# A change to a kernel

A Trainium2 kernel in raw Bass. Each change is traced through the code before it is run; then its result is given, and at the end why.

## The inputs

From the reference program:

~~~python
kernel_name = 'mk_decoder_preln_d1_seqx_r4_c10cc1'
~~~

The reference program's inputs, by name, type and shape:

~~~text
x: float32 [2, 512, 1024]
pos_BxS: int32 [2, 512]
ctx_1024: float32 [2, 1024, 256]
L0_attn_q_weight: float32 [1024, 1024]
L0_attn_q_scale: float32 [1024]
L0_attn_k_weight: float32 [256, 1024]
L0_attn_k_scale: float32 [256]
L0_attn_v_weight: float32 [256, 1024]
L0_attn_v_scale: float32 [256]
L0_attn_o_weight: float32 [1024, 1024]
L0_attn_o_scale: float32 [1024]
L0_xattn_attn_read_w: float32 [256, 3, 4]
L0_xattn_attn_read_g: float32 [768]
L0_xattn_attn_read_b: float32 [768]
L0_xattn_qkv_w: float32 [3, 256, 256]
L0_xattn_attn_wod_w: float32 [264, 256]
L0_xattn_attn_wab_w: float32 [112, 256]
L0_xattn_attn_wab_b: float32 [112]
L0_xattn_attn_du_w: float32 [256, 8]
L0_xattn_attn_du_b: float32 [256]
L0_xattn_mlp_read_w: float32 [256, 2, 4]
L0_xattn_mlp_read_g: float32 [512]
L0_xattn_mlp_read_b: float32 [512]
L0_xattn_mlp_wod_w: float32 [264, 1024]
L0_xattn_mlp_wab_w: float32 [112, 1024]
L0_xattn_mlp_wab_b: float32 [112]
L0_xattn_mlp_du_w: float32 [256, 8]
L0_xattn_mlp_du_b: float32 [256]
L0_ffn_gate: float32 [8, 16]
L0_ffn_kernel: float32 [1024, 1024]
L0_ffn_bias: float32 [1024]
L0_ffn_lora_A: float32 [16, 32, 1024]
L0_ffn_lora_B: float32 [16, 1024, 32]
L0_ffn_lora_A_shared: float32 [32, 1024]
L0_ffn_lora_B_shared: float32 [1024, 32]
~~~

## The kernel

This version passes the check below. Parts that the changes do not touch are left out, as marked.

~~~python
from contextlib import ExitStack
import numpy as np
import concourse.bass as bass
from concourse import mybir
F32 = mybir.dt.float32
F32R = mybir.dt.float32r
F16 = mybir.dt.float16
BF16 = mybir.dt.bfloat16
I32 = mybir.dt.int32
ALU = mybir.AluOpType
ACT = mybir.ActivationFunctionType
AX_X = mybir.AxisListType.X
ds = bass.ds
P = 128
B, S, D = 2, 512, 1024
T = B * S
NT = T // P
KC = D // P
QT = S // P
# ... lines 20 to 23 left out
QKV = D + 2 * KVD
A_SCALE = float(1.0 / np.sqrt(A_HD))
A_MAX = 3 * A_HD
A_ROWS = A_MAX + 2
# ... lines 28 to 34 stand in the diff
V_GAIN = 4.0
H, C, RH = 256, 4, 16
HS, DR, M = H // RH, 8, 1024
X_NH = 16
X_HD = H // X_NH
HALF = X_HD // 2
HC = P // C
NQ = 4
X_QUADS = X_NH // NQ
XI = X_QUADS * B
X_MAX = 3 * X_HD
X_ROWS = X_MAX + 2
X_LEAD = 12
X_SCORE_TILES = [(j + 2 * half, qt) for j in range(2) for half, qt in ((0, 0), (1, 3), (0, 3), (1, 0), (0, 1), (1, 2), (0, 2), (1, 1))]
X_PROB_TILES = [(kt, j + 2 * half) for kts in ((0, 3), (1, 2)) for j in range(2) for half, kt in ((1, kts[0]), (0, kts[1]), (1, kts[1]), (0, kts[0]))]
X_SCALE = float(1.0 / np.sqrt(X_HD))
N_A = (C - 1) * RH
N_AB = 2 * N_A + RH
N_Z = H + N_A
N_W = H + N_AB + DR
# ... lines 55 to 79 left out
def build_program(nc, d, out):
    ctx = ExitStack()
    with ctx:
        def sb(name, shape, dt=F32):
            return ctx.enter_context(nc.sbuf_tensor(name, shape, dt))
# ... lines 85 to 88 left out
        psum = ctx.enter_context(nc.psum_tensor("psum", [P, 8, 512], F32))
        cols = sb("cols", [P, N_COLS])
        rows = sb("rows", [P, N_ROWS])
        ident = sb("ident", [P, P])
        minus_half = sb("minus_half", [P, 4])
# ... lines 94 to 98 left out
        trig = sb("trig", [P, 3, NT, HALF])
# ... lines 100 to 105 left out
        x1 = region_x[:, :].rearrange("p (t n) -> p t n", t=NT)
        attT_hi, attT_lo = (region_a[:, n * KC * T // 2:(n + 1) * KC * T // 2].bitcast(F16).rearrange("p (i s) -> p i s", s=S) for n in range(2))
        o_in_hi, o_in_lo = (x.rearrange("p (c b) s -> p c (b s)", b=B) for x in (attT_hi, attT_lo))
        kern = region_a[:, :].bitcast(F16).rearrange("p (w c n) -> p w c n", w=2, c=KC)
# ... lines 110 to 117 left out
        x_in = region_p[:, 0:2 * D].rearrange("p (u n) -> p u n", u=2)
# ... lines 119 to 123 left out
        ang = region_p[:, _o:_o + NT * HALF].rearrange("p (t f) -> p t f", f=HALF)
        _o += NT * HALF
        trig_n, trig_r = (region_p[:, _o + n * 2 * NT * HALF:_o + (n + 1) * 2 * NT * HALF].rearrange("p (k t f) -> p k t f", k=2, f=HALF)
                          for n in range(2))
        ops = sb("ops", [P, 2 * XI * 2 * S], F16)
        qa_op = [ops[:, u * A_REP * S:(u + 1) * A_REP * S].rearrange("p (j n) -> p j n", j=A_REP) for u in range(OPS)]
        k_ops = ops[:, OPS * A_REP * S:OPS * (A_REP + 1) * S]
        k_op = [k_ops[:, u * S:(u + 1) * S] for u in range(OPS)]
        hi_st = sb("hi_st", [P, S], F16)
        lo_st = sb("lo_st", [P, S], F16)
# ... lines 134 to 139 stand in the diff
        mv = sb("mv", [P, 2, 2])
        ve = sb("ve", [P, 2, 1])
        rstd = sb("rstd", [P, 2, 1])
        v_all = sb("v_all", [P, NT, KVD])
        v_heads = v_all[:].rearrange("p a b -> p (a b)").rearrange("p (g t e) -> p g t e", g=A_KV, e=A_HD)
        v_steps = v_all[:].rearrange("p a b -> p (a b)").rearrange("p (i n) -> p i n", n=QT * A_HD)
        v_g = sb("v_g", [P, 3, QT, A_HD])
        mean_w = v_g[:].rearrange("p b t e -> p (b t e)")[:, 0:P]
        m_neg = sb("m_neg", [P, 3, 16])
# ... lines 149 to 154 stand in the diff
        wqkv = region_w[:, _o:_o + 6 * H].rearrange("p (s n) -> p s n", s=6)
        lora_bt = region_w[:, _o:_o + D]
        lora_at = region_w[:, _o + D:_o + D + KC * R2].bitcast(F16).rearrange("p (c w r) -> p c w r", c=KC, w=2)
        y0 = region_p[:, 2 * D:3 * D]
        h_st = region_p[:, 3 * D:4 * D]
        yn = sb("yn", [P, 3 * H])
        hT = v_all[:].rearrange("p t n -> p (t n)")[:, 0:D].rearrange("p (c n) -> p c n", c=KC)
        pair_sum = region_p[:, :].rearrange("p (b j n) -> p b j n", b=2, j=A_REP)
        prob_x = [region_p[:, 0:NQ * S], region_p[:, NQ * S:NQ * (2 * S - P)], region_w[:, 0:NQ * 2 * P], region_p[:, NQ * (2 * S - P):]]
        prob_x = [prob_x[k].rearrange("p (j n) -> p j n", j=NQ) for k in range(QT)]
        xo_sb = [v_all[:].rearrange("p t n -> p (t n)")[:, n * S:(n + 1) * S] for n in range(2)]
# ... lines 166 to 169 left out
        ynT = sb("ynT", [P, 6, P])
        den_inv, den_sel, spread = ynT[:, 0, :], ynT[:, 1, :].rearrange("p (k e) -> p k e", k=QT), ynT[:, 2:, :]
        x_mask = v_g[:].rearrange("p b t e -> p (b t e)")[:, 0:S // 2].bitcast(BF16)
        x_masked = [c_o[:, 0:S], c_o[:, S:2 * S], region_w[:, NQ * 2 * P:3 * S]]
        rot = yn[:, 0:2 * H]
        rope_a = yn[:, 2 * H:3 * H]
        mvs = sb("mvs", [P, 2 * NT])
        ves = sb("ves", [P, 1])
        rstds = sb("rstds", [P, NT])
        st3 = sb("st3", [P, 3, 2, 6])
        mv3 = sb("mv3", [P, 3, 2])
        ve3 = sb("ve3", [P, 3])
        rs3 = sb("rs3", [P, 3])
# ... lines 183 to 195 left out
        with nc.sbuf_tensor("sign_o_all", [P, KC, D], F16) as sign_o:
# ... lines 197 to 199 left out
        qx_op, kx_op = ([ops[:, (n * XI + u) * 2 * S:(n * XI + u + 1) * 2 * S].rearrange("p (j n) -> p j n", j=2) for u in range(XI)] for n in range(2))
        write1 = region_s[:, 0:2 * N_W].rearrange("p (k n) -> p k n", k=2)
        write2 = region_s[:, 2 * N_W:10 * N_W].rearrange("p (k n) -> p k n", k=KC)
# ... lines 203 to 205 left out
        lora_as = ynT[:].rearrange("p c n -> p (c n)")[:, 0:KC * RANK].rearrange("p (c r) -> p c r", c=KC)
        w_st = region_w[:, 3 * S:4 * S]
        w_hi, w_lo = (region_w[:, 4 * S + n * S // 2:4 * S + (n + 1) * S // 2].bitcast(F16) for n in range(2))
        lora_a = kv_in.rearrange("p c n -> p (c n)").rearrange("p (k n) -> p k n", k=R4)
        lora_b = ops[:, 0:R4 * 2 * D].bitcast(F32).rearrange("p (k n) -> p k n", k=R4)
        gate, gate_s = (region_w[:, 2 * D + n * NT * R8:2 * D + (n + 1) * NT * R8] for n in range(2))
        a_hi, a_lo = (region_p[:, n * D:(n + 1) * D].bitcast(F16).rearrange("p (b c r) -> p b c r", b=NT, c=KC) for n in range(2))
        b_eff = ops[:, OPS * A_REP * S:OPS * A_REP * S + 4 * D].bitcast(F32).rearrange("p (m n) -> p m n", m=2)
        def wait_apart(eng, *waits):
            waits = [(semaphore, eng.to_reg(value)) for semaphore, value in waits]
            eng.wait_ge(s_const, 48)
            for semaphore, value in waits:
# ... lines 218 to 223 stand in the diff
        def wait_weights(eng, c, o=False):
            eng.wait_ge(w_loaded[c % 2], 16 * (c // 2 + 1) + (0 if c % 2 else 32) + (64 if o else 0))
        def run_rounds(eng, round_):
            round_(0, 0, True, False, False, False)
            round_(1, 1, True, True, False, False)
            round_(2, 0, True, True, True, False)
            with eng.Fori(0, (NT - 4) // 2) as it:
                for u in (1, 0):
                    round_(it * 2 + 4 - u, u, True, True, True, True)
# ... lines 233 to 235 left out
        a_scr = scratch("a_scr", [2, NT, P, KC * RANK], F16)
        kern_scr = scratch("kern_scr", [2, P, 2 * KC, S], F16)
# ... lines 238 to 245 left out
        x_slot = [sem(f"x_slot{u}_loaded") for u in range(4)]
        w_loaded = [sem(f"w_loaded{u}") for u in range(2)]
        signs_done, abs_summed = sem("signs_done"), sem("abs_summed")
        made = sem("constants_made")
# ... lines 250 to 264 left out
        o_copied, den_rec, att_ready, att_hi_ready, att_lo_ready = sem("o_copied"), sem("den_rec"), sem("att_ready"), sem("att_hi_ready"), sem("att_lo_ready")
        lora_loaded, lora_mm, lora_ready, lora_stored = sem("lora_loaded"), sem("lora_mm"), sem("lora_ready"), sem("lora_stored")
        xw_loaded = sem("xw_loaded")
        op_mm, y0_ready, x1_ready = sem("op_mm"), sem("y0_ready"), sem("x1_ready")
        l_step, l_rstd, h_ready = sem("l_step"), sem("l_rstd"), sem("h_ready")
        hT_mm, hT_ready, y_mm = sem("hT_mm"), sem("hT_ready"), sem("y_mm")
        y_step, y_rstd, yn_ready = sem("y_step"), sem("y_rstd"), sem("yn_ready")
        ynT_mm, ynT_ready, qkv_mm = sem("ynT_mm"), sem("ynT_ready"), sem("qkv_mm")
        rope_step, vx_ready, rT_mm, r_hi, r_lo, qk_stored = (sem(n) for n in (
            "rope_step", "vx_ready", "rT_mm", "r_hi", "r_lo", "qk_stored"))
        xq_loaded = [sem(f"xq_loaded{u}") for u in range(4)]
        xm_loaded = sem("xm_loaded")
        xs_mm, xs_max, xmT_done, xm_hi, xm_lo = sem("xs_mm"), sem("xs_max"), sem("xmT_done"), sem("xm_hi"), sem("xm_lo")
# ... lines 278 to 280 left out
        w2_loaded, kern_loaded, lo_loaded = sem("w2_loaded"), sem("kern_loaded"), sem("lo_loaded")
        y_loaded, yT_ready = [sem(f"y_loaded{u}") for u in range(2)], sem("yT_ready")
        w_moved, w_hi_ready, w_lo_ready = sem("w_moved"), sem("w_hi_ready"), sem("w_lo_ready")
# ... lines 284 to 294 left out
        def _(sp):
            def load_x(i):
                sp.dma_start(x_a[:, i, :], d["x"][i * P:(i + 1) * P, :]).then_inc(x_slot[i % 4], 16)
# ... lines 298 to 375 left out
            sp.sem_inc(st_mm, 48)
# ... lines 377 to 381 left out
            sp.wait_ge(made, 5)
# ... lines 383 to 388 left out
            load_kern(0)
            for i in range(Q_EARLY, NI):
                store_q(i)
                if i == Q_EARLY + 5:
# ... lines 393 to 399 stand in the diff
            def store_kern(i):
                wait_apart(sp, (w_lo_ready, i + 1))
                for n, part in enumerate((w_hi, w_lo)):
                    sp.dma_start(kern_scr[n, :, ds(i, 1), :], part.unsqueeze(1)).then_inc(w_moved, 16)
# ... lines 404 to 411 left out
            for k in range(2, NI - 2):
# ... lines 413 to 416 left out
                if k % 3 == 0:
                    sp.dma_start(ctx_parts[:, k // 3 - 1, :], d["ctx"].rearrange("p w k n -> p (w k) n")[:, k // 3 - 1, :]).then_inc(xw_loaded, 16)
            sp.dma_start(wqkv, d["wqkv"].rearrange("p o k n -> p (o k) n")).then_inc(xw_loaded, 16)
# ... lines 420 to 423 left out
            sp.dma_start(read1, d["read1"]).then_inc(xw_loaded, 16)
            sp.wait_ge(den_done, 2 * NI + 2)
            load_x(0, 0)
            load_x(1, 1)
            load_max(NI - 1)
            store_kern(NI - 1)
            def store_qk(i):
                sp.wait_ge(r_hi, i + 1)
                sp.wait_ge(r_lo, i + 2)
                for side, slots in enumerate(((hi_st, hi_st, lo_st), (hi_st, lo_st, hi_st))):
                    for c, src in enumerate(slots):
                        for m in range(2):
                            at = (2 * side + m) * P
                            sp.dma_start(qk_scr[side, m * 8:(m + 1) * 8, c, :, i * P:(i + 1) * P], src[:, at:at + P]).then_inc(qk_stored, 16)
            def load_heads(i):
                u, b, qd = i % 4, i // X_QUADS, i % X_QUADS
                for side, dst in enumerate((qx_op[i], kx_op[i])):
                    for a in range(2):
# ... lines 442 to 457 stand in the diff
                for r, src in ((X_MAX, m_hi), (X_MAX + 1, m_lo)):
                    sp.dma_start(qx_op[i][r:P:64].rearrange("a j n -> a (j n)"), src[:]).then_inc(xm_loaded, 16)
            def store_y(i):
                u, b, qd = i % 2, i // X_QUADS, i % X_QUADS
                sp.wait_ge(xo_copied, i + 1)
                sp.dma_start(y_scr.rearrange("h e t -> (h e) t")[qd * P:(qd + 1) * P, b * S:(b + 1) * S], xo_sb[u]).then_inc(y_stored[u], 16)
            def by_token(scr, b):
                return scr[:, b * S:(b + 1) * S].rearrange("h (c n) -> h c n", c=P // X_NH)
            def load_sums(b):
                for u in range(2):
                    sp.wait_ge(y_stored[u], 16 * 2 * (b + 1))
                sp.dma_start(x_den[:, b, :], by_token(y_scr[:, X_HD, :], b)).then_inc(xden_moved, 16)
# ... lines 470 to 472 left out
            def load_y(i):
# ... lines 474 to 477 left out
                for k in range(2):
                    sp.dma_start(y_raw[u][:, k, :], y_scr[k * 8:(k + 1) * 8, 0:X_HD, i * P:(i + 1) * P]).then_inc(y_loaded[u], 16)
# ... lines 480 to 517 left out
            sp.sem_inc(f_mm, 1)
# ... lines 519 to 527 left out
                store_out(i)
            sp.wait_ge(out_stored, 16 * NT + 16)
        @block.gpsimd
        def _(pool):
# ... lines 532 to 537 stand in the diff
            def inverse_root(i):
                u = i % 2
                pool.wait_ge(ln_step, 4 * i + 4)
                pool.tensor_tensor(rstd[:, u, :], ve[:, u, :], minus_half[:, 0:1], ALU.pow).then_inc(ln_rstd, 1)
            pool.wait_ge(made, 4)
# ... lines 543 to 546 left out
            pool.memset(k_ops[A_MAX:A_ROWS, :].bitcast(F32), ONES).then_inc(made, 1)
            pool.wait_ge(made, 5)
            def values(i):
                if not (isinstance(i, int) and i < 3):
                    pool.wait_ge(pv_done, 4 * i - 4)
                pool.tensor_copy(v_g[:, i % 3].rearrange("p t e -> p (t e)").unsqueeze(1), v_steps[:, ds(i, 1), :]).then_inc(vg_ready, 1)
            def pair(i, n):
                pool.wait_ge(p_ready, 16 * i + 8 * n + 11)
                pool.wait_ge(den_done, 2 * i + n + 1)
                pool.tensor_tensor(pair_sum[:, n], prob_a[:, 2 * n], prob_a[:, 2 * n + 1], ALU.add).then_inc(pair_ready, 1)
            def split(i):
                pool.wait_ge(att_hi_ready, i + 1)
                pool.tensor_tensor(attT_lo[:, ds(i, 1), :], att.unsqueeze(1), attT_hi[:, ds(i, 1), :], ALU.subtract).then_inc(att_lo_ready, 1)
            def step(k, done=3, last=False):
                if not last:
                    values(k + 1)
                if done > 0:
                    pair(k - 1, 1)
                if done > 1:
# ... lines 566 to 571 stand in the diff
                pool.memset(den_sel[:, n, n * A_HD // QT:(n + 1) * A_HD // QT], 1.0).then_inc(made, 1)
                pool.tensor_copy(spread[:, n, :].rearrange("p (j e) -> p j e", j=A_REP),
                                 ident[:, n * A_HD // QT:P:A_HD].unsqueeze(2).broadcast_to([P, A_REP, A_HD])).then_inc(made, 1)
            pool.sem_inc(att_lo_ready, 1)
            pool.sem_inc(att_ready, 1)
            pool.sem_inc(den_done, 2)
# ... lines 578 to 586 left out
            step(NI - 2)
            step(NI - 1, last=True)
            pair(NI - 1, 1)
# ... lines 590 to 616 stand in the diff
                    pool.wait_ge(xp_ready, 16 * i + n + 1)
                    pool.affine_select(out=prob_x[kt][:, j, 0:P], in_=prob_x[kt][:, j, 0:P], compare_op=ALU.is_ge, fill=0.0, base=0,
                                       pattern=[[1, P]], channel_multiplier=-1).then_inc(xp_masked, 1)
                if i == 3:
# ... lines 621 to 627 stand in the diff
                if i > 0:
                    pool.wait_ge(W["w_mm"][0], i)
                pool.tensor_tensor(yT, y_raw[u], y_inv[u], ALU.mult).then_inc(yT_ready, 1)
            def write(k, i, h):
# ... lines 632 to 634 left out
                pool.tensor_tensor(a3, sp_b[:, 0:H].rearrange("p (s r) -> p s r", s=HS).unsqueeze(3).broadcast_to([P, HS, RH, C - 1]),
                                   sp_b[:, H:].rearrange("p (r c) -> p r c", r=RH).unsqueeze(1).broadcast_to([P, HS, RH, C - 1]),
                                   ALU.mult).then_inc(W["da_ready"][k], 1)
                pool.wait_ge(W["abar_ready"][k], i + 1)
                pool.tensor_tensor(h_a.rearrange("p (s r c) -> p s r c", s=HS, r=RH), h3[:, :, :, 0:C - 1], a3,
                                   ALU.mult).then_inc(W["ha_ready"][k], 1)
            def round_(i, u, first, second, dense, done):
                if first:
# ... lines 643 to 646 left out
                    pool.tensor_tensor(rs3[:, 0:2], ve3[:, 0:2], minus_half[:, 0:2], ALU.pow).then_inc(y2_rstd, 1)
# ... lines 648 to 655 left out
        def _(act):
# ... lines 657 to 743 left out
            def kern_hi(i):
                act.wait_ge(w_moved, 48 * i + 16)
                act.activation(w_hi, w_st, ACT.Copy, scale=F_GAIN).then_inc(w_hi_ready, 1)
            def step(k, done=3, last=False):
                for n in range(16):
# ... lines 749 to 755 left out
                    if n == 9 and not last:
# ... lines 757 to 762 left out
            step(NI - 1, last=True)
            att_hi(NI - 2)
            copy_values(NI - 1)
            att_hi(NI - 1)
# ... lines 767 to 810 stand in the diff
                        act.wait_ge(xpv_done, 2 * i - 1 + n // 8)
                    act.wait_ge(xst_mm, 16 * i + n + 1)
                    act.activation(prob_x[kt][:, j, :], psum[:, 4 + (16 * i + n) % 3, 0:S - kt * P], ACT.Exp, scale=X_SCALE).then_inc(xp_ready, 1)
                    if n == 5 and i > 0:
                        x_copy_out(i - 1)
                    if n == 8 and i + 1 < XI:
                        x_max_hi(i + 1)
            x_copy_out(XI - 1)
            def low_first(i):
                act.wait_ge(W["w_mm"][0], i + 1)
                act.activation(low[0], psum[0:DR, 1, 0:P], ACT.Copy).then_inc(W["low_ready"][0], 1)
            def low_second(i):
                act.wait_ge(W["w_mm"][1], 2 * i + 1)
                act.activation(low_in, psum[:, 2, H + N_AB:N_W], ACT.Copy).then_inc(W["low_ready"][1], 1)
            def low_turned(i):
                act.wait_ge(W["w_mm"][1], 2 * i + 2)
                act.activation(low[1], psum[0:DR, 3, 0:P], ACT.Copy).then_inc(W["low_ready"][1], 1)
# ... lines 828 to 879 left out
        def _(dve):
# ... lines 881 to 1069 left out
            def split_lo(i):
                dve.wait_ge(att_hi_ready, i + 1)
                dve.tensor_tensor(attT_lo[:, i, :], att, attT_hi[:, i, :], ALU.subtract).then_inc(att_lo_ready, 1)
            normalise(NI - 2)
            split_lo(NI - 2)
            invert(NI - 1)
# ... lines 1076 to 1109 stand in the diff
                dve.tensor_scalar(ve3[:], mv3[:, :, 1], LN_EPS, None, ALU.add).then_inc(y_step, 1)
                dve.wait_ge(y_rstd, i + 1)
                dve.wait_ge(rT_mm, i + 1)
                for o in range(3):
                    for h in range(2):
                        dve.tensor_scalar(yn[:, o * H + h * P:o * H + (h + 1) * P].rearrange("p (c n) -> p c n", c=4), y[h][:, :, o, :],
# ... lines 1116 to 1126 stand in the diff
                    dve.tensor_tensor(other, qk[:, :, 1 - e, :], angle(0 if e else 2), ALU.mult).then_inc(rope_step, 1)
                    dve.wait_ge(rope_step, 6 * i + 9 + 2 * e)
                    dve.tensor_tensor(to[:, :, e, :], to[:, :, e, :], other, ALU.add).then_inc(rope_step, 1)
# ... lines 1130 to 1153 stand in the diff
                dve.tensor_tensor(m_lo[:], psum[0:16, 3, 0:P], m_hi[:], ALU.subtract).then_inc(xm_lo, 1)
# ... lines 1155 to 1175 stand in the diff
                    k, m = i + 1 + (n + X_LEAD) // 16, (n + X_LEAD) % 16
                    if k < XI:
                        x_maximum(k, m)
                    if n == 8 and i + 1 < XI:
                        x_max_lo(i + 1)
                    if n == 12 and i == 5:
                        x_invert(0)
            def write_begin(k, i):
# ... lines 1184 to 1187 left out
                dve.tensor_tensor(z_b[:, 0:H], psum[:, bank + 1, H:2 * H], rows[:, slice(*ROWS[f"du{k + 1}"])], ALU.add).then_inc(w["z_ready"], 1)
                dve.tensor_tensor(z_b[:, H:], psum[:, bank, H:N_Z], wab[:, 0:N_A], ALU.add).then_inc(w["z_ready"], 1)
                dve.tensor_tensor(ab_b, psum[:, bank, N_Z:H + N_AB], wab[:, N_A:], ALU.add).then_inc(w["z_ready"], 1)
                dve.wait_ge(w["z_ready"], (4 - k) * i + 4 - k)
                dve.scalar_tensor_tensor(e_b, z_b, -1.0, z_b, ALU.mult, ALU.max).then_inc(w["az_ready"], 1)
# ... lines 1193 to 1304 left out
        def _(pe):
# ... lines 1306 to 1430 left out
            def values(i, kt, last=False):
# ... lines 1432 to 1437 left out
                for j in range(A_REP):
                    mm = pe.matmul(psum[j * 32:(j + 1) * 32, 6, :], v_g[:, i % 3, kt, :], prob_a[:, kt, j, :], start=(kt == 0), stop=(kt == QT - 1))
                mm.then_inc(pv_done, 1)
            def denominators(i, n):
# ... lines 1442 to 1444 left out
                for q in range(QT):
                    for j in range(A_REP):
                        mm = pe.matmul(psum[j * 32:(j + 1) * 32, 7, 0:P], den_sel[:, q, :], pair_sum[:, n, j, q * P:(q + 1) * P],
                                       start=(n == 0 and q == 0), stop=(n == 1 and q == QT - 1))
                mm.then_inc(den_done, 1)
            def spread_inverse(i):
                pe.wait_ge(den_rec, i + 1)
                for q in range(QT):
                    mm = pe.matmul(psum[:, 7, q * P:(q + 1) * P], spread[:, q, :], den_inv, start=True, stop=True)
# ... lines 1454 to 1483 left out
            def out_proj(i, h, begin=0, end=2 * KC):
                if begin == 0:
                    pe.wait_ge(y0_ready, 2 * i + 1 + h)
                for n in range(begin, end):
                    mm = pe.matmul(psum[:, h, :], (o_in_hi, o_in_lo)[n % 2][:, n // 2, ds(i * P, P)], sign_o[:, n // 2, h * 512:(h + 1) * 512],
                                   start=(n == 0), stop=(n == 2 * KC - 1))
                if end == 2 * KC:
                    mm.then_inc(op_mm, 1)
            def turn(bank, src, n, done):
                for c in range(n):
                    mm = pe.transpose(psum[:, bank + c // 4, (c % 4) * P:(c % 4 + 1) * P], src[:, c * P:(c + 1) * P], ident[:])
                mm.then_inc(done, 1)
            denominators(NI - 1, 0)
            pe.wait_ge(att_hi_ready, NI - 1)
            pe.wait_ge(att_lo_ready, NI)
            pe.sem_inc(y0_ready, 2)
            out_proj(0, 0)
# ... lines 1501 to 1577 stand in the diff
                          qx_op[i][at:at + X_ROWS, j % 2, kt * P:], start=True, stop=True).then_inc(xst_mm, 1)
            def x_sums(i, half):
                pe.wait_ge(xp_masked, 16 * i + 8 * half + 8)
                if half == 0 and i > 0:
                    pe.wait_ge(xo_copied, i)
                b, qd = i // X_QUADS, i % X_QUADS
                for kt in ((0, 3), (1, 2))[half]:
                    for j in range(NQ):
                        h = (qd * NQ + j) * 32
# ... lines 1587 to 1602 stand in the diff
                    if n % 2 == 1:
                        x_shifted(i, n)
                    if k < XI:
                        x_score(k, m)
                    if n % 2 == 0:
                        x_shifted(i, n)
                    if n == 7 and i + 1 < XI:
                        x_turn_max(i + 1)
# ... lines 1611 to 1614 left out
            x_sums(XI - 1, 1)
            def products_1():
                for c in range(2):
                    pe.matmul(psum[:, 0, 0:H + N_AB], yT[:, c, :], write1[:, c, 0:H + N_AB], start=(c == 0), stop=(c == 1))
                for c in range(2):
                    mm = pe.matmul(psum[0:DR, 1, 0:P], write1[:, c, H + N_AB:], yT[:, c, :], start=(c == 0), stop=(c == 1))
                mm.then_inc(W["w_mm"][0], 1)
            def products_2(part):
                for c in part:
                    mm = pe.matmul(psum[:, 2, 0:N_W], mlpT[:, c, :], write2[:, c, :], start=(c == 0), stop=(c == KC - 1))
# ... lines 1625 to 1639 left out
            def round_(i, u, first, second, dense, done):
# ... lines 1641 to 1666 left out
                if dense:
                    dense_hi(0, range(KC))
                    pe.wait_ge(fT_lo_ready, 2 * i - 2)
                    for c in range(KC):
                        mm = pe.matmul(psum[0:R2, 5, 0:P], lora_at[:, c, 0, :], fT_lo[:, c, :], start=False, stop=(c == KC - 1))
# ... lines 1672 to 1678 left out
                if first:
                    pe.wait_ge(h2T_ready, 2 * i + 2)
                    for c in range(KC):
                        mm = pe.matmul(psum[:, 6, c * 2 * HC:(c + 1) * 2 * HC], hT[:, c, :], read2[:, c, :], start=True, stop=True)
# ... lines 1683 to 1691 left out
                if first:
                    pe.wait_ge(y2T_ready, 4 * i + 4)
                    for n, bank in ((0, 0), (1, 6)):
                        for f in range(KC):
                            for k in range(2):
                                mm = pe.matmul(psum[:, bank + f // 4, (f % 4) * P:(f % 4 + 1) * P], ctx_w[:, n, k, f * P:(f + 1) * P], ynT[:, 2 * n + k, :],
                                               start=(k == 0), stop=(k == 1))
                        mm.then_inc(gu_mm, 1)
                if dense:
                    dense_lo(1, range(5, KC))
                    for h in range(2):
                        mm = pe.matmul(psum[:, 4 + h, :], axT, lora_bt[0:R2 + 1, h * 512:(h + 1) * 512], start=False, stop=True)
                    mm.then_inc(f_mm, 1)
# ... lines 1705 to 1711 stand in the diff
            run_rounds(pe, round_)
def kernel(**inputs):
    import concourse.bacc as bacc
# ... lines 1715 to 1721 left out
    return r.results[0]["out"].reshape(B, S, D)
# ... lines 1723 to 1763 left out
~~~

## The check

Each version is built for the chip and then run in the instruction-level simulator with its race detector on. The run must end, and the outputs must be finite and agree with the reference within bounds. A version can fail by a data race, a semaphore race, a deadlock, NaN or inf, wrong values, a read of memory that it has not written, or a refusal by the build. The simulator fills memory that was never written with NaN and refuses most reads of bytes that still belong to an earlier tile. The race detector takes semaphore waits and drains, with what follows from them, as order. Queue order serves between TensorE's matmuls and transposes, except in the row-tile case below; on another engine it does not order a compute instruction's write after an earlier compute instruction's read, whatever the distance. It also counts as data races, when nothing orders them, two engines on one PSUM bank and 32-partition quadrant, reads included; two matmuls from different row tiles of one tiling mode into one bank and quadrant; and two Pool instructions in which different Q7 cores both read or both write the same 16 partitions, the cores being counted from each operand's start partition. A wait on an engine's compute instruction covers its earlier compute instructions. Most reads of SBUF or PSUM bytes last written under another tensor's name are refused, padding included.

## Change 1, to the kernel above

~~~diff
--- before.py
+++ after.py
@@ -28,7 +28,7 @@
 NI = A_KV * B
 Q_BANKS = (0, 4, 5, 7)
 Q_EARLY = NI // 2
-OP_HT, OP_YN = 8, 15
+OP_ROT = 4
 LEAD = 10
 OPS = 6
 ONES = float(np.full(2, 1, np.float16).view(np.float32)[0])
@@ -134,6 +134,7 @@
         stage = [(hi_st[:], lo_st[:])] + [(qa_op[4 + n // 2][:, n % 2 * 2, :], qa_op[4 + n // 2][:, n % 2 * 2 + 1, :]) for n in range(3)]
         stage_late = [tuple(region_a[:, at + n * S // 2:at + (n + 1) * S // 2].bitcast(F16) for n in range(2))
                       for at in (2 * D, 3 * D, 6 * D, 7 * D)]
+        ones = sb("ones", [P, P], F16)
         m_hi = sb("m_hi", [16, P], F16)
         m_lo = sb("m_lo", [16, P], F16)
         st = sb("st", [P, 2, 2, 6])
@@ -149,6 +150,7 @@
         o_sb, den_sb, att = (region_w[:, n * S:(n + 1) * S] for n in range(3))
         v_x = region_w[:, 3 * S:3 * S + NT * 2 * H].rearrange("p (t n) -> p t n", t=NT)
         _o = 3 * S + NT * 2 * H
+        v_ones = v_x.rearrange("p t (h e) -> p t h e", e=32)[:, :, :, X_HD:]
         ctx_parts = region_w[:, _o:_o + 4 * M].rearrange("p (w n) -> p w n", w=4)
         ctx_w = region_w[:, _o:_o + 4 * M].rearrange("p (w k n) -> p w k n", w=2, k=2)
         _o += 4 * M
@@ -218,6 +220,9 @@
                 eng.wait_ge(semaphore, value)
         def stage_q(i):
             return stage[i % 4] if i < Q_EARLY else stage_late[i % 4]
+        def x_score_bank(i, m):
+            return m % 2 if i == 0 else (16 * i + m) % 3
+        X_FILL = {5: ((), (), range(0, 2)), 6: (range(2, 3), range(3, 4), range(4, 10)), 7: (range(10, 11), range(11, 12), range(12, 16))}
         def early_scores(i, half):
             n = 4 * (i - Q_EARLY) + 2 * half
             return range(n, min(n + 2, 16 + LEAD))
@@ -393,7 +398,7 @@
                     load_max(0)
                 store_adapters(i - Q_EARLY)
             def load_x(i, u):
-                sp.dma_start(x_in[:, u, :], d["x"][ds(i * P, P), :] if not isinstance(i, int) else d["x"][i * P:(i + 1) * P, :]).then_inc(x_slot[u], 16)
+                sp.dma_start(x_in[:, u, :], d["x"][i * P:(i + 1) * P, :]).then_inc(x_slot[u], 16)
             for u in range(4):
                 sp.wait_ge(staged_out[u], K_STORED + 32 * NI // 4)
             sp.wait_ge(c_ready, 6 + 2 * R4)
@@ -442,16 +447,21 @@
                         h = qd * NQ + 2 * a
                         sp.dma_start(dst[64 * a:64 * a + X_MAX],
                                      qk_scr[side, h:h + 2, :, :, b * S:(b + 1) * S].rearrange("j c d n -> (c d) j n")).then_inc(xq_loaded[u], 16)
+            for i in range(2, 4):
+                sp.wait_ge(x1_ready, i - 1)
+                load_x(i, i % 2)
             for i in range(NT - 1):
-                if i + 2 < NT:
-                    sp.wait_ge(x1_ready, i + 1)
-                    load_x(i + 2, i % 2)
-                store_qk(i)
                 if i == NT // 2:
-                    sp.wait_ge(made, 17)
                     sp.wait_ge(qk_stored, 192 * (NT // 2) + 192)
                 if i >= NT // 2:
                     load_heads(i - NT // 2)
+                store_qk(i)
+                if i + 4 < NT:
+                    sp.wait_ge(x1_ready, i + 3)
+                    load_x(i + 4, i % 2)
+                if i == 0:
+                    for a in (0, 64):
+                        sp.dma_start(ops[a + X_MAX:a + X_ROWS, XI * 2 * S:], ones[:]).then_inc(xm_loaded, 16)
             def load_max(i):
                 sp.wait_ge(xm_hi, i + 1)
                 sp.wait_ge(xm_lo, i + 1)
@@ -532,6 +542,7 @@
             pool.memset(ident[:], 0.0).then_inc(made, 1)
             pool.memset(mean_w, 1.0 / D).then_inc(made, 1)
             pool.memset(minus_half[:], -0.5).then_inc(made, 1)
+            pool.memset(ones[:].bitcast(F32), ONES)
             pool.wait_ge(made, 1)
             pool.affine_select(out=ident[:], in_=ident[:], compare_op=ALU.not_equal, fill=1.0, base=0,
                                pattern=[[-1, P]], channel_multiplier=1).then_inc(made, 1)
@@ -566,6 +577,7 @@
                     split(k - 2)
                 pair(k, 0)
             pool.wait_ge(qk_lo, NI + 4)
+            pool.memset(v_ones[:, 2:], 1.0)
             pool.memset(den_sel, 0.0).then_inc(made, 1)
             pool.wait_ge(made, 6)
             for n in range(QT):
@@ -590,27 +602,31 @@
             pool.wait_ge(att_lo_ready, NI + 1)
             pool.wait_ge(pv_done, 4 + QT * NI)
             pool.wait_ge(w_moved, 48 * NI)
-            pool.memset(v_x, 1.0).then_inc(made, 1)
-            for i in range(NT):
+            pool.memset(v_ones[:, 0:2], 1.0).then_inc(made, 1)
+            def norm_root(i):
                 pool.wait_ge(l_step, 5 * i + 5)
                 pool.tensor_tensor(rstds[:, i:i + 1], ves[:], minus_half[:, 0:1], ALU.pow).then_inc(l_rstd, 1)
-                if i == 1:
-                    pool.wait_ge(l_rstd, 2)
-                    for r in (32, 96):
-                        pool.memset(ops[r:r + 32, XI * 2 * S:].bitcast(F32), ONES).then_inc(made, 1)
-                    pool.wait_ge(made, 17)
+            def read_root(i):
+                pool.wait_ge(y_step, 10 * i + 10)
+                pool.tensor_tensor(rs3[:], ve3[:], minus_half[:, 0:3], ALU.pow).then_inc(y_rstd, 1)
+            norm_root(0)
+            norm_root(1)
+            for i in range(NT):
+                read_root(i)
+                if i == 0:
+                    pool.wait_ge(y_rstd, 1)
                     pool.memset(x_mask, 0.0).then_inc(made, 1)
-                    pool.wait_ge(made, 18)
+                    pool.wait_ge(made, 16)
                     pool.affine_select(out=x_mask[:, S - P:], in_=x_mask[:, S - P:], compare_op=ALU.is_ge, fill=-1e30, base=0,
                                        pattern=[[-1, P]], channel_multiplier=1).then_inc(made, 1)
-                pool.wait_ge(y_step, 10 * i + 10)
-                pool.tensor_tensor(rs3[:], ve3[:], minus_half[:, 0:3], ALU.pow).then_inc(y_rstd, 1)
+                if i + 2 < NT:
+                    norm_root(i + 2)
             def split_shared():
                 pool.wait_ge(xw_loaded, 16 * 7)
                 pool.tensor_scalar(lora_as, lora_as, F_GAIN, None, ALU.mult).then_inc(made, 1)
-                pool.wait_ge(made, 20)
+                pool.wait_ge(made, 18)
                 pool.tensor_copy(lora_at[:, :, 0, RANK:], lora_as).then_inc(made, 1)
-                pool.wait_ge(made, 21)
+                pool.wait_ge(made, 19)
                 pool.tensor_tensor(lora_at[:, :, 1, RANK:], lora_as, lora_at[:, :, 0, RANK:], ALU.subtract).then_inc(made, 1)
             for i in range(XI):
                 for n, (kt, j) in enumerate(X_PROB_TILES):
@@ -621,7 +637,7 @@
                     split_shared()
             pool.wait_ge(xp_masked, 16 * XI)
             pool.memset(axT[R2:R2 + 1, :], F_GAIN).then_inc(made, 1)
-            pool.wait_ge(made, 23)
+            pool.wait_ge(made, 21)
             def attended(i):
                 u = i % 2
                 pool.wait_ge(y_loaded[u], 64 * (i // 2 + 1))
@@ -767,44 +783,48 @@
             act.wait_ge(made, 15)
             g0, b0 = COLS["g1"][0], COLS["b1"][0]
             act.sem_inc(qk_stored, 192)
+            def x_max_hi(i):
+                act.wait_ge(xmT_done, i + 1)
+                if i > 0:
+                    act.wait_ge(xm_loaded, 32 * i + 32)
+                act.activation(m_hi[:], psum[0:16, 3, 0:P], ACT.Copy).then_inc(xm_hi, 1)
             def rotated_hi(i):
                 act.wait_ge(rT_mm, i + 2)
                 act.wait_ge(qk_stored, 192 * i + 192)
-                act.activation(hi_st[:], psum[:, 6, :], ACT.Copy).then_inc(r_hi, 1)
-            def x_round(i, first=False):
+                act.activation(hi_st[:], psum[:, 6 if i == NT - 1 else 2, :], ACT.Copy).then_inc(r_hi, 1)
+            def copy_turned(i):
                 act.wait_ge(hT_mm, i + 1)
                 for h in range(2):
                     act.activation(hT[:, 4 * h:4 * h + 4, :], psum[:, 2 + h, :].rearrange("p (c n) -> p c n", c=4), ACT.Copy).then_inc(hT_ready, 1)
-                if not first:
+            def load_later():
+                act.wait_ge(op_mm, 2 * NT)
+                act.dma_start(write1, d["write1"]).then_inc(w2_loaded, 16)
+                act.dma_start(write2, d["write2"]).then_inc(w2_loaded, 16)
+                act.wait_ge(w_moved, 48 * NI)
+                act.dma_start(kern.rearrange("p w c n -> p w (c n)"), kern_scr.rearrange("w p c n -> p w (c n)")).then_inc(kern_loaded, 16)
+            copy_turned(0)
+            for i in range(NT):
+                if i > 0:
                     rotated_hi(i - 1)
                 act.wait_ge(ynT_mm, i + 1)
                 for n in range(6):
                     act.activation(ynT[:, n, :], psum[:, 6 + n // 4, (n % 4) * P:(n % 4 + 1) * P], ACT.Identity,
                                    scale=cols[:, g0 + n:g0 + n + 1], bias=cols[:, b0 + n:b0 + n + 1]).then_inc(ynT_ready, 1)
+                if i + 1 < NT:
+                    copy_turned(i + 1)
+                else:
+                    x_max_hi(0)
                 act.wait_ge(qkv_mm, i + 1)
-                act.activation(v_x[:, ds(i, 1), :].rearrange("p o (h e) -> p (o h) e", e=32)[:, :, 0:X_HD],
-                               psum[:, 5, 0:H].rearrange("p (h e) -> p h e", e=X_HD), ACT.Copy).then_inc(vx_ready, 1)
-            x_round(0, first=True)
-            with act.Fori(1, NT - 1) as i:
-                x_round(i)
-            act.wait_ge(op_mm, 2 * NT)
-            act.dma_start(write1, d["write1"]).then_inc(w2_loaded, 16)
-            act.dma_start(write2, d["write2"]).then_inc(w2_loaded, 16)
-            act.wait_ge(w_moved, 48 * NI)
-            act.dma_start(kern.rearrange("p w c n -> p w (c n)"), kern_scr.rearrange("w p c n -> p w (c n)")).then_inc(kern_loaded, 16)
-            x_round(NT - 1)
+                act.activation(v_x[:, i, :].rearrange("p (h e) -> p h e", e=32)[:, :, 0:X_HD],
+                               psum[:, 7, 0:H].rearrange("p (h e) -> p h e", e=X_HD), ACT.Copy).then_inc(vx_ready, 1)
+                if i == NT - 2:
+                    load_later()
             rotated_hi(NT - 1)
-            def x_max_hi(i):
-                act.wait_ge(xmT_done, i + 1)
-                if i > 0:
-                    act.wait_ge(xm_loaded, 32 * i)
-                act.activation(m_hi[:], psum[0:16, 3, 0:P], ACT.Copy).then_inc(xm_hi, 1)
             def x_copy_out(i):
                 act.wait_ge(xpv_done, 2 * i + 2)
                 if i >= 2:
                     act.wait_ge(y_stored[i % 2], 16 * (i // 2))
                 act.activation(xo_sb[i % 2], psum[:, 7, :], ACT.Copy).then_inc(xo_copied, 1)
-            x_max_hi(0)
             for i in range(XI):
                 for n, (kt, j) in enumerate(X_PROB_TILES):
                     if i > 0 and n % 8 == 0:
@@ -1076,34 +1096,34 @@
             normalise(NI - 1)
             split_lo(NI - 1)
             dve.wait_ge(trig_done, 4)
-            def residual(i, u, use, h_done):
+            def residual(i):
+                u = i % 2
                 for h in range(2):
                     dve.wait_ge(op_mm, 2 * i + h + 1)
-                    if h == 0 and h_done is not None:
-                        dve.wait_ge(hT_mm, h_done)
                     dve.scalar_tensor_tensor(y0[:, h * 512:(h + 1) * 512], psum[:, h, :], 1.0 / V_GAIN, c_o[:, h * 512:(h + 1) * 512],
                                              ALU.mult, ALU.mult).then_inc(y0_ready, 1)
                 dve.wait_ge(y0_ready, 2 * i + 4)
-                dve.wait_ge(x_slot[u], 32 + 16 * use)
-                dve.tensor_tensor(x1[:, ds(i, 1), :], y0.unsqueeze(1), x_in[:, u:u + 1, :], ALU.add).then_inc(x1_ready, 1)
-                wait_apart(dve, (x1_ready, i + 1))
+                dve.wait_ge(x_slot[u], 48 + 16 * (i // 2))
+                dve.tensor_tensor(x1[:, i, :], y0, x_in[:, u, :], ALU.add).then_inc(x1_ready, 1)
+                dve.wait_ge(x1_ready, i + 1)
                 for h in range(2):
-                    dve.bn_stats(st[:, 0, h, :], x1[:, ds(i, 1), h * 512:(h + 1) * 512]).then_inc(l_step, 1)
-                wait_apart(dve, (l_step, 5 * i + 2))
+                    dve.bn_stats(st[:, 0, h, :], x1[:, i, h * 512:(h + 1) * 512]).then_inc(l_step, 1)
+                dve.wait_ge(l_step, 5 * i + 2)
                 dve.bn_aggr(mv[:, 0, :], st[:, 0]).then_inc(l_step, 1)
                 dve.wait_ge(l_step, 5 * i + 3)
-                dve.tensor_copy(mvs[:, ds(2 * i, 2)], mv[:, 0, :]).then_inc(l_step, 1)
+                dve.tensor_copy(mvs[:, 2 * i:2 * i + 2], mv[:, 0, :]).then_inc(l_step, 1)
                 dve.tensor_scalar(ves[:], mv[:, 0, 1:2], LN_EPS, None, ALU.add).then_inc(l_step, 1)
                 dve.wait_ge(l_rstd, i + 1)
-                dve.tensor_scalar(h_st, x1[:, ds(i, 1), :].rearrange("p o n -> p (o n)"), mvs[:, ds(2 * i, 1)], rstds[:, ds(i, 1)],
-                                  ALU.subtract, ALU.mult).then_inc(h_ready, 1)
+                if i > 0:
+                    dve.wait_ge(hT_mm, i)
+                dve.tensor_scalar(h_st, x1[:, i, :], mvs[:, 2 * i:2 * i + 1], rstds[:, i:i + 1], ALU.subtract, ALU.mult).then_inc(h_ready, 1)
             def read(i):
                 dve.wait_ge(y_mm, i + 1)
                 y = [psum[:, 4 + h, 0:4 * 3 * HC].rearrange("p (c o n) -> p c o n", c=4, o=3) for h in range(2)]
                 for o in range(3):
                     for h in range(2):
                         dve.bn_stats(st3[:, o, h, :], y[h][:, :, o, :]).then_inc(y_step, 1)
-                wait_apart(dve, (y_step, 10 * i + 6))
+                dve.wait_ge(y_step, 10 * i + 6)
                 for o in range(3):
                     dve.bn_aggr(mv3[:, o, :], st3[:, o]).then_inc(y_step, 1)
                 dve.wait_ge(y_step, 10 * i + 9)
@@ -1116,11 +1136,11 @@
                                           mv3[:, o, 0:1], rs3[:, o:o + 1], ALU.subtract, ALU.mult).then_inc(yn_ready, 1)
             def rope(i):
                 dve.wait_ge(qkv_mm, i + 1)
-                qk = psum[:, 4, :].rearrange("p (h e f) -> p h e f", e=2, f=HALF)
+                qk = psum[:, 6, :].rearrange("p (h e f) -> p h e f", e=2, f=HALF)
                 to = rot.rearrange("p (h e f) -> p h e f", e=2, f=HALF)
                 other = rope_a.rearrange("p (h f) -> p h f", f=HALF)
                 def angle(k):
-                    return trig[:, k, ds(i, 1), :].broadcast_to([P, 2 * X_NH, HALF])
+                    return trig[:, k, i:i + 1, :].broadcast_to([P, 2 * X_NH, HALF])
                 for e in range(2):
                     dve.tensor_tensor(to[:, :, e, :], qk[:, :, e, :], angle(1), ALU.mult).then_inc(rope_step, 1)
                 for e in range(2):
@@ -1130,24 +1150,12 @@
                     dve.wait_ge(rope_step, 6 * i + 10 + 2 * e)
             def split(i):
                 dve.wait_ge(r_hi, i + 1)
-                dve.tensor_tensor(lo_st[:], psum[:, 6, :], hi_st[:], ALU.subtract).then_inc(r_lo, 1)
-            dve.sem_inc(rT_mm, 1)
-            residual(0, 0, 1, None)
-            read(0)
-            residual(1, 1, 1, 1)
-            rope(0)
-            with dve.Fori(0, NT // 2 - 1) as it:
-                for u in range(2):
-                    i = it * 2 + 1 + u
-                    read(i)
-                    split(i - 1)
-                    residual(i + 1, u, it + 2, i + 1)
-                    rope(i)
+                dve.tensor_tensor(lo_st[:], psum[:, 6 if i == NT - 1 else 2, :], hi_st[:], ALU.subtract).then_inc(r_lo, 1)
             def x_maximum(i, m):
                 j, qt = X_SCORE_TILES[m]
                 w = (qt + 1) * P
                 dve.wait_ge(xs_mm, 16 * i + m + 1)
-                dve.tensor_tensor_reduce(x_masked[(16 * i + m) % 3][:, 0:w], psum[:, (16 * i + m) % 3, 0:w], x_mask[:, S - w:], -1.0, 3e38,
+                dve.tensor_tensor_reduce(x_masked[(16 * i + m) % 3][:, 0:w], psum[:, x_score_bank(i, m), 0:w], x_mask[:, S - w:], -1.0, 3e38,
                                          ALU.add, ALU.min, accum_out=m_neg[:, i % 3, 4 * j + qt:4 * j + qt + 1]).then_inc(xs_max, 1)
             def x_max_lo(i):
                 dve.wait_ge(xm_hi, i + 1)
@@ -1155,21 +1163,27 @@
             def x_invert(b):
                 dve.wait_ge(xden_moved, 32 * b + 16)
                 dve.reciprocal(x_den[:, b, :], x_den[:, b, :]).then_inc(xden_rec, 1)
-            dve.wait_ge(made, 19)
-            for m in range(0, 4):
-                x_maximum(0, m)
-            read(NT - 1)
-            split(NT - 2)
-            for m in range(4, 11):
-                x_maximum(0, m)
+            dve.sem_inc(rT_mm, 1)
+            residual(0)
+            residual(1)
+            dve.wait_ge(made, 17)
+            for i in range(NT):
+                if i > 0:
+                    rope(i - 1)
+                read(i)
+                if i > 0:
+                    split(i - 1)
+                if i + 2 < NT:
+                    residual(i + 2)
+                for part in X_FILL.get(i, ()):
+                    for m in part:
+                        x_maximum(0, m)
+            x_max_lo(0)
             rope(NT - 1)
-            for m in range(11, 13):
-                x_maximum(0, m)
+            for m in range(4):
+                x_maximum(1, m)
             split(NT - 1)
-            for m in range(13, 16):
-                x_maximum(0, m)
-            x_max_lo(0)
-            for m in range(X_LEAD):
+            for m in range(4, X_LEAD):
                 x_maximum(1, m)
             for i in range(XI):
                 for n in range(16):
@@ -1501,77 +1515,68 @@
             denominators(NI - 1, 1)
             out_proj(0, 1)
             spread_inverse(NI - 1)
-            pe.wait_ge(att_hi_ready, NI)
-            pe.wait_ge(att_lo_ready, NI + 1)
-            pe.wait_ge(xw_loaded, 16 * 6)
+            def x_turn_max(i):
+                pe.wait_ge(xs_max, 16 * i + 16)
+                if i > 0:
+                    pe.wait_ge(xm_lo, i)
+                pe.transpose(psum[0:16, 3, 0:P], m_neg[:, i % 3, :], ident[:]).then_inc(xmT_done, 1)
             def turn_rotated(i):
                 pe.wait_ge(rope_step, 6 * i + 12)
-                turn(6, rot, 4, rT_mm)
+                turn(6 if i == NT - 1 else 2, rot, 4, rT_mm)
+            def turn_tile(i):
+                pe.wait_ge(h_ready, i + 1)
+                pe.wait_ge(r_lo, i)
+                turn(2, h_st, KC, hT_mm)
             def x_score(i, m):
                 if m == 0:
                     pe.wait_ge(xq_loaded[i % 4], 64 * (i // 4 + 1))
                 j, qt = X_SCORE_TILES[m]
                 at = 64 * (j // 2)
-                if 16 * i + m >= 3:
-                    pe.wait_ge(xs_max, 16 * i + m - 2)
-                pe.matmul(psum[:, (16 * i + m) % 3, 0:(qt + 1) * P], qx_op[i][at:at + X_MAX, j % 2, qt * P:(qt + 1) * P],
+                if (i, m) == (0, 0):
+                    pe.wait_ge(y0_ready, 2 * NT + 2)
+                if i == 0 and m >= 2:
+                    pe.wait_ge(xs_max, m - 1)
+                if i > 0:
+                    pe.wait_ge(xs_max, 16 if i == 1 and m < 3 else 16 * i + m - 2)
+                pe.matmul(psum[:, x_score_bank(i, m), 0:(qt + 1) * P], qx_op[i][at:at + X_MAX, j % 2, qt * P:(qt + 1) * P],
                           kx_op[i][at:at + X_MAX, j % 2, 0:(qt + 1) * P], start=True, stop=True).then_inc(xs_mm, 1)
-            def x_round(i, first=False, last=False):
-                pe.wait_ge(h_ready, i + 1)
-                turn(2, h_st, KC, hT_mm)
-                if not last:
-                    out_proj(i + 1, 0, 0, OP_HT)
-                else:
-                    pe.wait_ge(y0_ready, 2 * NT + 2)
-                    for m in range(0, 2):
-                        x_score(0, m)
+            def x_fill(i, part):
+                for m in X_FILL[i][part] if i in X_FILL else ():
+                    x_score(0, m)
+            def x_round(i):
                 pe.wait_ge(hT_ready, 2 * i + 2)
-                pe.wait_ge(vx_ready, i + 1)
-                pe.wait_ge(rope_step, 6 * i + 6)
                 for c in range(KC):
                     mm = pe.matmul(psum[:, 4 + c // 4, (c % 4) * 3 * HC:(c % 4 + 1) * 3 * HC], hT[:, c, :], read1[:, c, :], start=True, stop=True)
                 mm.then_inc(y_mm, 1)
-                if last:
-                    x_score(0, 2)
-                if not first:
+                x_fill(i, 0)
+                if i + 2 < NT:
+                    out_proj(i + 2, 1, 0, OP_ROT)
+                if i > 0:
                     turn_rotated(i - 1)
-                if not last:
-                    out_proj(i + 1, 0, OP_HT)
-                    out_proj(i + 1, 1, 0, OP_YN)
-                else:
-                    for m in range(3, 6):
-                        x_score(0, m)
+                x_fill(i, 1)
+                if i + 2 < NT:
+                    out_proj(i + 2, 1, OP_ROT)
                 pe.wait_ge(yn_ready, 6 * i + 6)
-                pe.wait_ge(r_lo, i + 1)
+                pe.wait_ge(vx_ready, i + 1)
                 turn(6, yn, 6, ynT_mm)
-                if not last:
-                    out_proj(i + 1, 1, OP_YN)
-                else:
-                    for m in range(6, 11):
-                        x_score(0, m)
+                if i + 1 < NT:
+                    turn_tile(i + 1)
+                if i + 3 < NT:
+                    out_proj(i + 3, 0)
+                x_fill(i, 2)
+                if i == NT - 1:
+                    x_turn_max(0)
                 pe.wait_ge(ynT_ready, 6 * i + 6)
                 for o in range(3):
                     for k in range(2):
-                        mm = pe.matmul(psum[:, 4 + o // 2, (o % 2) * H:(o % 2 + 1) * H], ynT[:, 2 * o + k, :], wqkv[:, 2 * o + k, :],
+                        mm = pe.matmul(psum[:, 6 + o // 2, (o % 2) * H:(o % 2 + 1) * H], ynT[:, 2 * o + k, :], wqkv[:, 2 * o + k, :],
                                        start=(k == 0), stop=(k == 1))
                 mm.then_inc(qkv_mm, 1)
-            pe.sem_inc(vx_ready, 1)
-            pe.sem_inc(rope_step, 6)
-            pe.sem_inc(r_lo, 1)
-            x_round(0, first=True)
-            with pe.Fori(1, NT - 1) as i:
-                x_round(i)
-            x_round(NT - 1, last=True)
-            def x_turn_max(i):
-                pe.wait_ge(xs_max, 16 * i + 16)
-                if i > 0:
-                    pe.wait_ge(xm_lo, i)
-                pe.transpose(psum[0:16, 3, 0:P], m_neg[:, i % 3, :], ident[:]).then_inc(xmT_done, 1)
             def x_shifted(i, n):
                 kt, j = X_PROB_TILES[n]
                 at = 64 * (j // 2)
                 if n == 0:
-                    pe.wait_ge(xm_loaded, 32 * (i + 1))
+                    pe.wait_ge(xm_loaded, 32 * (i + 2))
                 if 16 * i + n >= 3:
                     pe.wait_ge(xp_ready, 16 * i + n - 2)
                 pe.matmul(psum[:, 4 + (16 * i + n) % 3, 0:S - kt * P], kx_op[i][at:at + X_ROWS, j % 2, kt * P:(kt + 1) * P],
@@ -1587,16 +1592,27 @@
                         mm = pe.matmul(psum[j * 32:(j + 1) * 32, 7, kt * P:], v_x[:, b * QT + kt, h:h + 32], prob_x[kt][:, j, :],
                                        start=(kt == 0), stop=(kt == 2), skip_group_check=True)
                 mm.then_inc(xpv_done, 1)
-            for m in range(11, 13):
-                x_score(0, m)
+            pe.sem_inc(vx_ready, 1)
+            pe.sem_inc(rope_step, 6)
+            pe.sem_inc(r_lo, 1)
+            for h in range(2):
+                out_proj(1, h)
+            turn_tile(0)
+            out_proj(2, 0)
+            pe.wait_ge(att_hi_ready, NI)
+            pe.wait_ge(att_lo_ready, NI + 1)
+            pe.wait_ge(xw_loaded, 16 * 6)
+            for i in range(NT):
+                x_round(i)
+            for m in range(4):
+                if m == 0:
+                    pe.wait_ge(r_lo, NT)
+                x_score(1, m)
             turn_rotated(NT - 1)
-            for m in range(13, 16):
-                x_score(0, m)
-            x_turn_max(0)
+            for m in range(4, X_LEAD):
+                x_score(1, m)
             pe.wait_ge(r_lo, NT + 1)
             pe.wait_ge(vx_ready, NT + 1)
-            for m in range(X_LEAD):
-                x_score(1, m)
             for i in range(XI):
                 for n in range(16):
                     k, m = i + 1 + (n + X_LEAD) // 16, (n + X_LEAD) % 16
@@ -1705,7 +1721,7 @@
             pe.wait_ge(xo_copied, XI)
             pe.wait_ge(w2_loaded, 16 * 7)
             pe.wait_ge(kern_loaded, 16 * 3)
-            pe.wait_ge(made, 23)
+            pe.wait_ge(made, 21)
             pe.sem_inc(mlp_ready, 2)
             pe.sem_inc(W["hn_ready"][1], 2)
             pe.sem_inc(out_ready, 1)
~~~

### Trace

1. The hunks, in order:
   - Constants: `OP_HT, OP_YN` become `OP_ROT = 4`.
   - New tile `ones` [128,128] F16, view `v_ones` of `v_x`, helper `x_score_bank`, table `X_FILL`.
   - SP: `load_x` takes static indices. The loads of x tiles 2 and 3 move ahead, `load_heads` goes before `store_qk`, and two DMAs write the ones rows of `kx_op`, raising `xm_loaded`.
   - Pool: an early memset of `ones`, an early memset of `v_ones[:, 2:]`, a late one of `v_ones[:, 0:2]`, then the `norm_root`/`read_root` loop with `x_mask` built at i = 0. The `made` waits drop by 2.
   - ACT: unrolled loop, `copy_turned`, rotated bank 2 (6 for the last tile), v values from bank 7, `xm_loaded` offset raised by 32.
   - DVE: unrolled `residual`, `read`, `rope`, `split`, with the new wait `made` 17 before the loop.
   - PE: reordered `x_round`, `turn_tile`, `x_fill`, banks 6 and 7 for qkv.
   - PE tail: the wait on `made` is 21.

2. `ones`: `pool.memset(ones[:].bitcast(F32), ONES)` has no increment. SP reads the tile in `sp.dma_start(ops[a + X_MAX:a + X_ROWS, XI * 2 * S:], ones[:])`. SP has earlier passed `sp.wait_ge(made, 5)`, and the fifth increment comes from Pool instructions behind this memset. A wait covers earlier ones, so the bytes are written first. The destination is 2 rows x 8192 elements = 16384, equal to 128 x 128. Columns from 8192 on are the `kx_op` half, rows 48-49 and 112-113, while `load_heads` writes rows 0-47 and 64-111. These are disjoint.

3. `xm_loaded`: two DMAs give 32, and each `load_max(i)` adds 32. Tile 0 is therefore complete at 64 = `32 * (0 + 2)`. For i = 1 ACT waits for 64, after the load of tile 0. For i = 7 PE waits for 288 = 32 + 8*32. The counts agree.

4. `v_ones`: `v_x` starts at 3S, 512 words per tile. Tiles 0 and 1 cover 3S to 5S, which are `w_st`, `w_hi`, `w_lo`, so their memset stays behind `w_moved`. Tiles 2 to 7 cover 5S to 11S and are now written after `qk_lo` NI + 4. Whether an earlier user of those words is still live depends on lines left out, so nothing is claimed. ACT writes only columns e < 16 of each group and Pool writes e >= 16. PE's `x_sums` waits on `xp_masked`, a Pool increment that follows both memsets.

5. `made`, recounted. Old code: the `v_x` memset, then two memsets of the ones rows, then `pool.wait_ge(made, 17)`. So the `v_x` memset gave 15, which matches `act.wait_ge(made, 15)`. Then the `x_mask` memset gave 18 and the select 19, matching the old `dve.wait_ge(made, 19)`. New code: `v_ones[:, 0:2]` gives 15, the `x_mask` memset 16 (`pool.wait_ge(made, 16)`), the select 17. After that `lora_as` gives 18, the copy 19, the subtract 20, `axT` 21. All new constants fit these totals. The value 17 exists only once the affine_select on `x_mask` has completed.

6. Where does Pool issue that select, and what stands in front of it? The sequence is `norm_root(0)`, `norm_root(1)`, then at i = 0 `read_root(0)`, whose first line is `pool.wait_ge(y_step, 10 * i + 10)`, that is `y_step` >= 10. Next come `pool.wait_ge(y_rstd, 1)`, the `x_mask` memset, and the select. So `made` = 17 needs `y_step` = 10.

7. Who raises `y_step`? DVE's `read(i)`: six `bn_stats`, three `bn_aggr`, one `tensor_scalar` on `ve3`, total 10. Its own wait `dve.wait_ge(y_step, 10 * i + 6)` after the six statistics at i = 0 asks for 6, which shows a start from zero. No printed `sem_inc` touches `y_step`. So `y_step` = 10 needs `read(0)` to have run on DVE.

8. Where does DVE stand? Its stream is `dve.sem_inc(rT_mm, 1)`, `residual(0)`, `residual(1)`, `dve.wait_ge(made, 17)`, and then the loop with `read(0)`. The wait precedes `read(0)`. Can the two residuals complete? `residual(0)` needs `op_mm` 2 from `out_proj(0, *)`, `x_slot` 48, and `l_rstd` 1 from `norm_root(0)` after `l_step` 5. `residual(1)` needs `op_mm` 4 from PE's `out_proj(1, h)`, whose `y0_ready` waits are 3 and 4 against a base of 2 plus the two raises of `residual(0)`. It then needs `l_rstd` 2 after `l_step` 10, and `hT_mm` 1 from `turn_tile(0)`, which waits only for `h_ready` 1 and `r_lo` 0. All are met, so DVE arrives at `made` 17.

9. Could another increment supply 17? At that point Pool has given 15 and is held at `y_step` >= 10. The later `made` increments in `split_shared` sit behind the same Pool wait. The removed ones-row memsets were the other two increments, and the new `ones` memset raises nothing. If an unseen engine raised `made` here, Pool's exact waits of 16 and 17 would no longer match the old totals. The cycle is: DVE waits for Pool's select, Pool waits for DVE's `read(0)`. In the old code the select was at i = 1 and the DVE wait came after the rounds through NT - 2, which is why it could be met.

10. The other engines at that moment: PE runs `out_proj(2, 0)`, for which `y0_ready` is 5 or more, and issues the read products of tile 0. It goes on to `out_proj(2, 1, 0, OP_ROT)`, needing 6, then stops at `yn_ready` 6, which also needs `read(0)`. ACT stops at `ynT_mm` 1. SP has loaded x tiles 2 and 3, then stops at `store_qk(0)` on `r_hi` 1. Nobody can free DVE.

11. Banks, briefly. The qkv products use 6 and 7: `turn(6, yn, 6, ...)` uses 6 and the first half of 7, and ACT's six copies (`ynT_ready`) complete before qkv overwrites them. The value copy of bank 7 is guarded by `vx_ready`. `x_score_bank(0, m)` uses 0 and 1, and the wait `y0_ready` 2*NT + 2 stands before the first score. No fault was found here, and none of this is reached.

12. Weighing: the cross wait of steps 6 to 9 is certain on every schedule and is met at the first tile of the second stage. A race from the early `v_ones[:, 2:]` memset is only possible and rests on unprinted lines. The expected result is a run that stops with DVE at `made` 17 and Pool at `y_step` 10.

Verdict before the run: it deadlocks (chance of passing: 3 in 100).

### Result

The version deadlocked.

~~~text
DeadlockException: Deadlock detected!
simulate(): machine quiescent with 16 timeline(s) still parked — deadlock:
  core 0 I-1084: parked on SemWait { wait: SyncWait { sync_type: semaphore, id: 166, ant_name: Some("y_step"), wait_mode: sem_ge_imm, wait_value: Some(10), wait_reg: None }, receive_overhead_ns: 35 }
  core 0 I-2476: parked on SemWait { wait: SyncWait { sync_type: semaphore, id: 169, ant_name: Some("ynT_mm"), wait_mode: sem_ge_imm, wait_value: Some(1), wait_reg: None }, receive_overhead_ns: 8 }
[cut]
~~~

## Trying a fix

Steps 6 to 9 found this. Instruction I-1084 on `y_step` 10 is Pool's `read_root(0)`; `ynT_mm` 1 is ACT's wait; the rest is cut. DVE's `made` 17 wait must follow `read(0)`; the first mask reader is the fill at i = 5, so it belongs there.

~~~diff
--- before.py
+++ after.py
@@ -1167,5 +1167,4 @@
             residual(0)
             residual(1)
-            dve.wait_ge(made, 17)
             for i in range(NT):
                 if i > 0:
@@ -1176,4 +1175,6 @@
                 if i + 2 < NT:
                     residual(i + 2)
+                if i == 5:
+                    dve.wait_ge(made, 17)
                 for part in X_FILL.get(i, ()):
                     for m in part:
~~~

DVE can now run `read(0)`, which gives Pool `y_step` 10, the mask and then `norm_root(2)`. Every `x_maximum` still follows `made` 17, and Pool's order stays, so increment 16 still comes after ACT's wait for 15. The counts of the later rounds close when recounted. The remaining risk is a fault the deadlock hid. Chance of passing: 85 in 100.

The patched version passed the check.

The run confirms that `read(0)` ends the cycle and that the check finds no further fault; the patched version was not run on a chip. The patch cures the fault and gives up no part of the change: the wait is moved, not dropped, and still stands ahead of the first `x_maximum`. The code shows another place, building `x_mask` in Pool after `norm_root(1)` and before `read_root(0)`. There `pool.wait_ge(y_rstd, 1)` would have to go, since `read_root(0)` itself raises `y_rstd`. No run tested this.

## Why change 1 failed

The rule comes from the code: a blocked engine stream cannot issue its own later instruction, so a wait must not stand before work on which its own increment depends. Before the change, DVE's wait for the mask came after the rounds through NT - 2, so the reads that Pool needed had already been issued. A chip would hang too (not run). The Trainium skill's page on debugging hangs lists unsatisfiable semaphore waits as a usual cause.

The trace in hindsight. The forecast of a deadlock was right, by the true cause. Steps 6 to 8 and the cycle in step 9 decided it, and they hold. Recounted, the ten increments of `y_step`, the `made` totals and the `xm_loaded` values hold as well. Step 10's stopping place for ACT and step 12's for Pool are both borne out by the message.

Step 4 left the earlier users of the words under `v_ones[:, 2:]` open because their lines are left out. The patched version keeps that memset and passed, so the checker found no race there. Step 9's argument against an unseen engine raising `made` is wrong in a detail: Pool's printed waits in the changed part are for 16, 18, 19 and 21, the wait for 17 is DVE's, and all are waits for at least a count, so a surplus would not by itself fail them. The deadlock rules out such a rescue.

To carry over. When a setup step moves behind a wait on another engine's progress, or a wait for it moves ahead of a loop, check that the waiting engine has already issued the instruction which that setup step itself waits for.
